# A change to a kernel

A Trainium2 kernel in raw Bass. Each change is traced through the code before it is run; then its result is given, and at the end why.

## The inputs

From the reference program:

~~~python
kernel_name = 'mk_xattn_ffn_d1_seqx_r8_6e47cb'
~~~

The reference program's inputs, by name, type and shape:

~~~text
x: float32 [4, 256, 128]
ctx_1024: float32 [4, 512, 128]
L0_xattn_cos: float32 [512, 32]
L0_xattn_sin: float32 [512, 32]
L0_xattn_ln_lat_g: float32 [128]
L0_xattn_ln_lat_b: float32 [128]
L0_xattn_ln_ctx_g: float32 [128]
L0_xattn_ln_ctx_b: float32 [128]
L0_xattn_Wq: float32 [128, 1024]
L0_xattn_Wkv: float32 [128, 2048]
L0_xattn_Wo: float32 [1024, 128]
L0_xattn_bo: float32 [128]
L0_ffn_gamma1: float32 [128]
L0_ffn_Wq: float32 [128, 128]
L0_ffn_bq: float32 [128]
L0_ffn_Wdown: float32 [128, 64]
L0_ffn_bdown: float32 [64]
L0_ffn_Wup: float32 [64, 256]
L0_ffn_bup: float32 [256]
L0_ffn_Wo: float32 [128, 128]
L0_ffn_bo: float32 [128]
L0_ffn_gamma2: float32 [128]
L0_ffn_Wg: float32 [128, 8]
L0_ffn_bg: float32 [8]
L0_ffn_We: float32 [8, 128, 128]
~~~

## The kernel

This version passes the check below. Parts that the changes do not touch are left out, as marked.

~~~python
import concourse.bass as bass
from concourse import mybir
from contextlib import ExitStack
fp32 = mybir.dt.float32
fp32r = mybir.dt.float32r
ALU = mybir.AluOpType
ACT = mybir.ActivationFunctionType
AX = mybir.AxisListType.X
NB = 4
NT = 256
NS = 512
D = 128
H = 16
DH = 64
HALF = DH // 2
INNER = H * DH
PAIRS = H // 2
NPAIR = NB * PAIRS
TT = NT // 128
SC = NS // 128
LN_EPS = 1e-5
RMS_EPS = 1e-6
SCALE = DH ** -0.5
EXP_LOW = 1.6701700790245659e-05
EXP_HIGH = 59874.141715197818
G = 16
GD = D // G
L = 64
NE = 8
SCALE2 = GD ** -0.5
KV_AHEAD = 2
LAST_SLOT = NPAIR + 2 * PAIRS
POST_STEPS = {
    (1, "a"): "norm0", (1, "b"): "norm1", (1, "c"): "norm2", (2, "a"): "norm3", (2, "b"): "out_proj",
    (3, "c"): "h_T", (4, "a"): "query_down", (4, "b"): "keyval2", (8, "b"): "o_T", (8, "c"): "out_proj2",
    (10, "c"): "h2_T", (11, "a"): "gate", (13, "a"): "moe0", (13, "b"): "moe1", (14, "a"): "moe2", (14, "b"): "moe3",
}
LATE_STEPS = {
    (10, "c"): "o_T", (11, "a"): "out_proj2", (12, "c"): "h2_T", (13, "c"): "gate",
    (15, "a"): "moe0", (15, "b"): "moe1", (15, "c"): "moe2", (16, "a"): "moe3",
}
OWN_STEPS = {
    "weigh_0b": [(7, "early"), (7, "late")], "reduce_0": [(7, "late"), (10, "early")], "reduce_1": [(8, "early"), (10, "early")],
    "mean_square": [(9, 0), (11, 1)], "root_norm": [(10, "first"), (12, "early")],
    "gate_exps": [(11, None), (13, None)], "gates": [(12, "first"), (15, "first")],
    "sum_experts_0": [(14, 0), (16, 0)], "sum_experts_1": [(16, 0), (16, 1)],
}
PREP_STEPS = {(4, "c"): "ctx_T", (5, "c"): "lat_T"}
FIRST_STEPS = [("ctx_T", 0), ("cos_T", 0), ("sin_T", 0), ("lat_T", 0)]
def stands(step, b, slot, place):
    return OWN_STEPS[step][b == NB - 2] == (slot - PAIRS * (b + 1), place)
def side_step(slot, pos):
    for b in range(NB):
        at = (slot - PAIRS * (b + 1), pos)
        name = POST_STEPS.get(at)
        if b == NB - 2 and (at[0] >= 8 or name in LATE_STEPS.values()):
            name = LATE_STEPS.get(at)
        if name:
            return name, b
        name = PREP_STEPS.get((slot - PAIRS * (b - 1), pos)) if b else None
        if name:
            return name, b
    return None
TAIL_BANKS = {
    ("moe1", NB - 2): 1, ("moe3", NB - 2): 1,
    ("norm0", NB - 1): 1, ("norm1", NB - 1): 2, ("norm2", NB - 1): 3, ("norm3", NB - 1): 4, ("out_proj", NB - 1): 5,
    ("h_T", NB - 1): 2, ("query_down", NB - 1): 3, ("keyval2", NB - 1): 4, ("o_T", NB - 1): 2,
    ("out_proj2", NB - 1): 3, ("h2_T", NB - 1): 4, ("gate", NB - 1): 5,
    ("moe0", NB - 1): 0, ("moe1", NB - 1): 1, ("moe2", NB - 1): 2, ("moe3", NB - 1): 3,
}
SIDE_BANKS = 6
def side_order():
    steps = list(FIRST_STEPS)
    for slot in range(-KV_AHEAD, LAST_SLOT):
        for pos in "abc":
            if side_step(slot, pos):
                steps.append(side_step(slot, pos))
    order, used = {}, [0] * SIDE_BANKS
    for step in steps:
        k = TAIL_BANKS.get(step, 0)
        order[step] = (k, used[k])
        used[k] += 1
    return order
SIDE = side_order()
def value_units(slot):
    b, p = divmod(slot, PAIRS)
    if p >= PAIRS - 2 and b + 1 < NB:
        first = 8 * (b + 1) + 2 * (p - (PAIRS - 2))
        return [first, first + 1]
    if 1 <= p <= 4 and 0 <= b < NB:
        return [8 * b + 3 + p]
    return []
def value_units_before(slot):
    return sum(len(value_units(s)) for s in range(-KV_AHEAD, slot))
def xattn_ffn(nc, x, ctx, cos, sin, ln_lat_g, ln_lat_b, ln_ctx_g, ln_ctx_b, Wq, Wkv, Wo, bo,
              gamma1, f_Wq, f_bq, f_Wdown, f_bdown, f_Wup, f_bup, f_Wo, f_bo, gamma2, f_Wg, f_bg, f_We, out):
    es = ExitStack()
    with es:
        def sb(name, shape, dt=fp32):
            return es.enter_context(nc.sbuf_tensor(name, shape, dt))
        def pb(name):
            return es.enter_context(nc.psum_tensor(name, [128, 512], fp32))
        def sem(name):
            return es.enter_context(nc.semaphore(name))
        x_in = sb("x_in", [128, NB * TT, D])
        ctx_in = sb("ctx_in", [128, 2, SC, D])
        cos_in = sb("cos_in", [128, SC, HALF])
        sin_in = sb("sin_in", [128, SC, HALF])
        prod = sb("prod", [128, TT, G * G * GD])
        wk_in, wv_in = (prod[:, 0, i * INNER:(i + 1) * INNER] for i in range(2))
        wq_in = prod[:, 1, 0:INNER]
        trig4 = prod[:, 1, INNER:2 * INNER].rearrange("p (w c r i) -> p w c r i", w=2, c=SC, r=4)
        cosT = sb("cosT", [128, NS])
        sinT = sb("sinT", [128, NS])
        vec = sb("vec", [128, 6])
        CTX_G, CTX_B, LAT_G, LAT_B, GAM1, GAM2 = (vec[:, i:i + 1] for i in range(6))
        bdown_c = sb("bdown_c", [L, 1])
        bo_r = sb("bo_r", [128, D])
        fbo_r = sb("fbo_r", [128, D])
        fbq_r = sb("fbq_r", [128, D])
        fbup_r = sb("fbup_r", [128, 2 * D])
        fbg_r = sb("fbg_r", [128, NE])
        ident = sb("ident", [128, 128])
        sum_rows = sb("sum_rows", [128, 56])
        spread = sb("spread", [128, PAIRS, 128], fp32r)
        wkA = sb("wkA", [128, 2, INNER], fp32r)
        wkB = sb("wkB", [128, 2, INNER], fp32r)
        wqD = sb("wqD", [128, 2, H, 2, DH], fp32r)
        wvS = sb("wvS", [128, 2, INNER], fp32r)
        wo = sb("wo", [128, PAIRS, D])
        fwq = sb("fwq", [128, D])
        fwdown = sb("fwdown", [128, L])
        fwup = sb("fwup", [L, 2 * D])
        fwo = sb("fwo", [128, D])
        fwg = sb("fwg", [128, NE])
        fwe = sb("fwe", [128, NE, D])
        c_stat = sb("c_stat", [128, SC, 6])
        c_mv = sb("c_mv", [128, SC, 2])
        c_rstd = sb("c_rstd", [128, SC])
        ctx_n = sb("ctx_n", [128, SC, D])
        l_stat = sb("l_stat", [128, TT, 6])
        l_mv = sb("l_mv", [128, TT, 2])
        l_rstd = sb("l_rstd", [128, TT])
        lat_2 = sb("lat_2", [128, TT, D])
        ctxT_f = sb("ctxT_f", [128, NS])
        latT_f = sb("latT_f", [128, NT])
        ctxT = sb("ctxT", [128, 2, NS], fp32r)
        latT = sb("latT", [128, 2, NT], fp32r)
        kcos = sb("kcos", [128, 2, NS])
        ksin = sb("ksin", [128, 2, NS])
        krot = sb("krot", [128, 2, NS])
        ks = sb("ks", [128, 3, 2, NS], fp32r)
        qs = sb("qs", [128, 2, 2, 2, NT], fp32r)
        v = sb("v", [128, SC, INNER])
        e = sb("e", [128, 4, SC, NT])
        esum = sb("esum", [128, 4, 2, NT])
        u = sb("u", [128, PAIRS, NT])
        spread_f = u[:, :, 0:128]
        on = sb("on", [128, PAIRS, NT])
        moe = on[:, :, :].rearrange("p g n -> p (g n)").rearrange("p (t e d) -> p t e d", t=TT, e=NE)
        rec = sb("rec", [128, NT])
        recS = sb("recS", [128, 2, NT], fp32r)
        f_stat = sb("f_stat", [128, TT, 6])
        f_mv = sb("f_mv", [128, TT, 2])
        f_rstd = sb("f_rstd", [128, TT])
        xl = sb("xl", [128, 2, TT, D])
        rr1 = sb("rr1", [128, TT])
        ss2 = sb("ss2", [128, TT])
        rr2 = sb("rr2", [128, TT])
        hn = sb("hn", [128, TT, D])
        hT = sb("hT", [128, NT])
        oT = sb("oT", [128, NT])
        hn2 = sb("hn2", [128, TT, D])
        q2 = sb("q2", [128, TT, D])
        dT = sb("dT", [L, NT])
        kv2 = sb("kv2", [128, TT, 2 * D])
        att = sb("att", [128, TT, G, G])
        amax = sb("amax", [128, TT, G])
        aden = sb("aden", [128, TT, G])
        o2 = sb("o2", [128, TT, D])
        h2T = sb("h2T", [128, NT])
        gl = sb("gl", [128, TT, NE])
        gmax = sb("gmax", [128, TT])
        gden = sb("gden", [128, TT])
        gate = sb("gate", [128, TT, NE])
        half_p = sb("half_p", [128, SC])
        sc_bank = [pb(f"sc{i}") for i in range(2)]
        pj_q = pb("pj_q")
        pj_k = [pb(f"pj_k{i}") for i in range(2)]
        pv_bank = pb("pv")
        sum_bank = pb("sums")
        side_banks = [pb("side")] + sc_bank + [pj_q] + pj_k
        ld = {n: sem(f"ld_{n}") for n in ("wk", "trig", "x", "wv", "wq", "bias", "wo", "ffn")}
        ld_ctx = [sem(f"ld_ctx{b}") for b in range(NB)]
        ld_vec = [sem(f"ld_vec{i}") for i in range(6)]
        s_const = sem("s_const")
        s_trig = sem("s_trig")
        s_wkhi = sem("s_wkhi")
        s_wqhi = sem("s_wqhi")
        s_wvhi = sem("s_wvhi")
        s_wk = sem("s_wk")
        s_wq = sem("s_wq")
        s_wv = sem("s_wv")
        s_spread = sem("s_spread")
        s_cstat = sem("s_cstat")
        s_crstd = sem("s_crstd")
        s_ctxn = sem("s_ctxn")
        s_lstat = sem("s_lstat")
# ... lines 209 to 262 left out
        def f(ap):
            return ap.bitcast(fp32)
        block = es.enter_context(nc.Block())
        def made(name, b):
            k, n = SIDE[name, b]
            return s_side[k], n + 1
        def taken(name, b):
            k, n = SIDE[name, b]
            return s_side_free[k], n + 1
        @block.sync
        def _(sp):
# ... lines 274 to 276 left out
            def load_ctx(b):
                if b >= 2:
                    sp.wait_ge(s_ctxn, b - 1)
                sp.dma_start(ctx_in[:, b % 2, :, :], ctx_v[:, SC * b:SC * b + SC, :]).then_inc(ld_ctx[b], 16)
            def load_vec(columns):
                for i in columns:
                    col = (ln_ctx_g, ln_ctx_b, ln_lat_g, ln_lat_b, gamma1, gamma2)[i]
                    sp.dma_start(vec[:, i:i + 1], col.rearrange("(p a) -> p a", a=1)).then_inc(ld_vec[i], 16)
# ... lines 285 to 297 left out
            for dst, row in ((bo_r, bo), (fbo_r, f_bo), (fbq_r, f_bq), (fbup_r, f_bup), (fbg_r, f_bg)):
                sp.dma_start(dst[:, :], row.rearrange("(a n) -> a n", a=1).to_broadcast([128, row.shape[0]]))\
                    .then_inc(ld["bias"], 16)
            for b in range(2, NB):
                load_ctx(b)
            for b in range(NB):
                if b < NB - 1:
                    sp.wait_ge(s_y, TT * (b + 1))
                else:
                    sp.wait_ge(s_mix, TT * NE)
                sp.dma_start(out_v[b], x_in[:, TT * b:TT * b + TT, :]).then_inc(s_out, 16)
            sp.wait_ge(s_out, 16 * NB)
        @block.tensor
        def _(pe):
            def split3(out_ap, w_hi, w_lo, m_hi, m_lo):
                nc.tensor.matmul(out_ap, w_hi, m_hi, start=True, stop=False)
                nc.tensor.matmul(out_ap, w_hi, m_lo, start=False, stop=False)
                return nc.tensor.matmul(out_ap, w_lo, m_hi, start=False, stop=True)
# ... lines 316 to 329 left out
            def queries(j):
                b, p = divmod(j, PAIRS)
                if p == 0:
                    pe.wait_ge(s_latT, b + 1)
                if j == 0:
                    pe.wait_ge(s_wq, 1)
                if j:
                    pe.wait_ge(s_qlo, j)
                for h in range(2):
                    w = wqD[:, :, 2 * p + h, :, :].rearrange("k s t d -> k s (t d)")
                    last = split3(pj_q[:, h * NT:(h + 1) * NT], w[:, 0, :], w[:, 1, :], latT[:, 0, :], latT[:, 1, :])
                last.then_inc(s_qproj, 1)
            def values(n, slot):
                b, unit = divmod(n, 8)
                half, c = divmod(unit, SC)
                if n == 0:
                    pe.wait_ge(s_wv, 1)
                if n >= 2:
                    pe.wait_ge(s_v, n - 1)
                pe.wait_ge(s_kmul, 2 * min(slot + KV_AHEAD + 1, NPAIR))
                rows = slice(128 * c, 128 * c + 128)
                cols = slice(512 * half, 512 * half + 512)
                split3(pj_k[n % 2][:, :], ctxT[:, 0, rows], ctxT[:, 1, rows], wvS[:, 0, cols], wvS[:, 1, cols])\
                    .then_inc(s_vproj, 1)
# ... lines 354 to 367 left out
            def times_values(j):
                b, p = divmod(j, PAIRS)
                pe.wait_ge(s_clip, 2 * j + 2)
                pe.wait_ge(s_v, 8 * b + (4 if p < PAIRS // 2 else 8))
                if j:
                    pe.wait_ge(s_u, j)
                for c in range(SC):
                    for h in range(2):
                        col = 128 * p + DH * h
                        last = nc.tensor.matmul(pv_bank[DH * h:DH * h + DH, 0:NT], v[:, c, col:col + DH],
                                                e[:, (2 * j + h) % 4, c, :], start=(c == 0), stop=(c == SC - 1))
                last.then_inc(s_pv, 1)
            def sums(j):
# ... lines 381 to 384 left out
                else:
                    pe.wait_ge(s_clip, 2 * j + 2)
                    source, chunks = e, SC
                if p == 1 and b:
                    pe.wait_ge(s_rec, b)
                if j == 1:
                    pe.wait_ge(s_const, 2)
                w = sum_rows[:, 24 - 8 * (p // 2):56 - 8 * (p // 2)]
                for c in range(chunks):
                    for g in range(4):
                        last = nc.tensor.matmul(sum_bank[32 * g:32 * g + 32, 0:NT], w,
                                                source[:, (2 * (j - 1) + g) % 4, c, :],
                                                start=(p == 1 and c == 0), stop=(p == PAIRS - 1 and c == chunks - 1))
                last.then_inc(s_sum, 1)
            def transposes(side, tiles):
                for t, tile in enumerate(tiles):
                    last = nc.tensor.transpose(side[:, 128 * t:128 * t + 128], tile, ident[:, :])
                return last
            def side_product(name, b):
                k, n = SIDE[name, b]
                side = side_banks[k]
                source = {"query_down": "h_T", "out_proj2": "o_T",
                          "gate": "h2_T"}.get(name)
                if source:
                    pe.wait_ge(*taken(source, b))
# ... lines 410 to 415 left out
                elif k >= 4:
                    pe.wait_ge(s_kmul, 2 * NPAIR)
                    pe.wait_ge(s_v, 8 * NB)
                if name == "ctx_T":
                    if b == 0:
                        pe.wait_ge(s_const, 1)
                    pe.wait_ge(s_ctxn, b + 1)
                    last = transposes(side, [ctx_n[:, c, :] for c in range(SC)])
                elif name in ("cos_T", "sin_T"):
                    which = int(name == "sin_T")
                    pe.wait_ge(s_trig, 4 * (which + 1))
                    last = transposes(side, [trig4[:, which, c, :, :].rearrange("p r i -> p (r i)") for c in range(SC)])
                elif name == "lat_T":
                    pe.wait_ge(s_latn, b + 1)
                    last = transposes(side, [lat_2[:, t, :] for t in range(TT)])
                elif name.startswith("norm"):
                    if name == "norm0":
                        pe.wait_ge(s_recS, b + 1)
                    if name == "norm0" and b == 0:
                        pe.wait_ge(s_spread, 1)
                    for i in range(2):
# ... lines 437 to 440 left out
                elif name == "out_proj":
                    if b == 0:
                        pe.wait_ge(ld["wo"], 16)
                    for t in range(TT):
                        for p in range(PAIRS):
                            if t == 0 and p % 2 == 0:
                                pe.wait_ge(*taken(f"norm{p // 2}", b))
                            last = nc.tensor.matmul(side[:, t * D:(t + 1) * D], on[:, p, 128 * t:128 * t + 128],
                                                    wo[:, p, :], start=(p == 0), stop=(p == PAIRS - 1))
                elif name == "h_T":
                    pe.wait_ge(s_hn, b + 1)
                    last = transposes(side, [hn[:, t, :] for t in range(TT)])
                elif name == "query_down":
                    if b == 0:
                        pe.wait_ge(ld["ffn"], 16 * 6)
# ... lines 456 to 458 left out
                    last = nc.tensor.matmul(side[0:L, NT:2 * NT], fwdown[:, :], hT[:, :], start=True, stop=True)
                elif name == "keyval2":
                    pe.wait_ge(s_dT, b + 1)
                    for t in range(TT):
                        last = nc.tensor.matmul(side[:, 2 * D * t:2 * D * (t + 1)], dT[:, 128 * t:128 * t + 128],
                                                fwup[:, :], start=True, stop=True)
                elif name == "o_T":
                    pe.wait_ge(s_o2, b + 1)
                    last = transposes(side, [o2[:, t, :] for t in range(TT)])
                elif name == "out_proj2":
                    for t in range(TT):
                        last = nc.tensor.matmul(side[:, t * D:(t + 1) * D], oT[:, 128 * t:128 * t + 128], fwo[:, :],
                                                start=True, stop=True)
                elif name == "h2_T":
                    pe.wait_ge(s_hn2, b + 1)
                    last = transposes(side, [hn2[:, t, :] for t in range(TT)])
                elif name == "gate":
                    for t in range(TT):
                        last = nc.tensor.matmul(side[:, t * NE:(t + 1) * NE], h2T[:, 128 * t:128 * t + 128], fwg[:, :],
# ... lines 478 to 483 left out
            def side_at(slot, pos):
                step = side_step(slot, pos)
                if step:
                    side_product(*step)
            for name, b in FIRST_STEPS:
                side_product(name, b)
            for slot in range(-KV_AHEAD, LAST_SLOT):
# ... lines 491 to 495 left out
                if 0 <= slot + 1 < NPAIR:
                    queries(slot + 1)
                if 2 <= slot <= NPAIR and slot % 2 == 0:
                    sums(slot - 1)
                if 0 <= slot < NPAIR:
# ... lines 501 to 508 left out
        def _(act):
            def own(ins):
                own.n += 1
                ins.then_inc(own_act, 1)
                act.wait_ge(own_act, own.n)
# ... lines 514 to 517 left out
            def key_hi(j):
                act.wait_ge(s_krot, j + 1)
                if j >= 3:
                    act.wait_ge(s_score, 4 * (j - 3) + 4)
                for h in range(2):
                    rows = slice(DH * h, DH * h + DH)
                    nc.scalar.activation(ks[rows, j % 3, h, :], krot[rows, j % 2, :], ACT.Copy).then_inc(s_khi, 1)
            def query_hi(j):
                act.wait_ge(s_qproj, j + 1)
                if j >= 2:
                    act.wait_ge(s_score, 4 * (j - 2) + 4)
                nc.scalar.activation(qs[:, j % 2, 0, :, :].rearrange("p h n -> p (h n)"), pj_q[:, :], ACT.Copy)\
                    .then_inc(s_qhi, 1)
            def value_copy(n):
                b, unit = divmod(n, 8)
                half, c = divmod(unit, SC)
                act.wait_ge(s_vproj, n + 1)
                if b:
                    act.wait_ge(s_pv, PAIRS * (b - 1) + (PAIRS // 2 if half == 0 else PAIRS))
                nc.scalar.activation(v[:, c, 512 * half:512 * half + 512], pj_k[n % 2][:, :], ACT.Copy).then_inc(s_v, 1)
            def exps(j, h):
                for half in range(2):
                    n = 4 * j + 2 * h + half
                    act.wait_ge(s_score, n + 1)
                    if j >= 2 and h == 0 and half == 0:
                        act.wait_ge(s_pv, j - 1)
                        act.wait_ge(s_esum, 2 * (j - 1))
                    nc.scalar.activation(e[:, (2 * j + h) % 4, 2 * half:2 * half + 2, :].rearrange("p c n -> p (c n)"),
                                         sc_bank[n % 2][:, :], ACT.Exp, scale=SCALE).then_inc(s_exp, 1)
            def attention_copy(j):
                act.wait_ge(s_pv, j + 1)
                if j >= PAIRS:
                    act.wait_ge(*taken(f"norm{j % PAIRS // 2}", j // PAIRS - 1))
                nc.scalar.activation(u[:, j % PAIRS, :], pv_bank[:, 0:NT], ACT.Copy).then_inc(s_u, 1)
            def side_taken(slot, pos):
                step = side_step(slot, pos)
                if step:
                    take(*step)
            def take(name, b):
                k = SIDE[name, b][0]
                side, free = side_banks[k], s_side_free[k]
                if name == "ctx_T":
                    act.wait_ge(*made(name, b))
                    if b == 0:
# ... lines 562 to 567 left out
                elif name in ("cos_T", "sin_T"):
                    act.wait_ge(*made(name, b))
                    dst = cosT if name == "cos_T" else sinT
                    nc.scalar.activation(dst[:, :], side[:, :], ACT.Copy).then_inc(free, 1)
                elif name == "lat_T":
                    act.wait_ge(*made(name, b))
                    if b == 0:
# ... lines 575 to 578 left out
                    nc.scalar.activation(latT_f[:, :], side[:, 0:NT], ACT.Identity, scale=LAT_G, bias=LAT_B)\
                        .then_inc(free, 1)
                elif name == "h_T":
                    if b == 0:
                        act.wait_ge(ld_vec[4], 16)
                    act.wait_ge(*made(name, b))
                    nc.scalar.activation(hT[:, :], side[:, 0:NT], ACT.Copy, scale=GAM1).then_inc(free, 1)
                elif name == "query_down":
                    if b == 0:
                        act.wait_ge(ld["bias"], 16 * 6)
                    act.wait_ge(*made(name, b))
                    nc.scalar.activation(dT[:, :], side[0:L, NT:2 * NT], ACT.Identity, bias=bdown_c[:, :])\
                        .then_inc(s_dT, 1)
                elif name == "o_T":
                    act.wait_ge(*made(name, b))
                    nc.scalar.activation(oT[:, :], side[:, 0:NT], ACT.Copy).then_inc(free, 1)
                elif name == "h2_T":
                    if b == 0:
                        act.wait_ge(ld_vec[5], 16)
                    act.wait_ge(*made(name, b))
                    nc.scalar.activation(h2T[:, :], side[:, 0:NT], ACT.Copy, scale=GAM2).then_inc(free, 1)
                elif name.startswith("moe") and b < NB - 1:
                    t, half = divmod(int(name[3]), 2)
                    if name == "moe0":
                        act.wait_ge(s_gate, b + 1)
                    if half == 0 and b:
                        act.wait_ge(s_y, TT * (b - 1) + t + 1)
                    act.wait_ge(*made(name, b))
                    for i in range(4):
                        last = nc.scalar.activation(moe[:, t, 4 * half + i, :], side[:, D * i:D * i + D], ACT.Copy,
                                                    scale=gate[:, t, 4 * half + i:4 * half + i + 1])
                        last.then_inc(free if i == 3 else s_moe, 1)
            act.wait_ge(ld["wk"], 16)
# ... lines 612 to 622 left out
            def second_layer(slot, t):
                for b in range(NB):
                    if slot - PAIRS * (b + 1) == 5 + t:
                        act.wait_ge(s_attm, TT * b + t + 1)
                        a = att[:, t, :, :].rearrange("p h g -> p (h g)")
                        nc.scalar.activation(a, a, ACT.Exp, scale=SCALE2).then_inc(s_atte, 1)
            def gate_exps(slot):
                for b in range(NB):
                    if stands("gate_exps", b, slot, None):
                        act.wait_ge(s_glm, b + 1)
                        a = gl[:, :, :].rearrange("p t n -> p (t n)")
                        nc.scalar.activation(a, a, ACT.Exp).then_inc(s_gle, 1)
            for slot in range(-KV_AHEAD, LAST_SLOT):
# ... lines 636 to 651 left out
                second_layer(slot, 0)
                gate_exps(slot)
        def products(engine, t, hh):
            q_v = q2[:, t, :].rearrange("p (h d) -> p h d", h=G)[:, 8 * hh:8 * hh + 8, :]
            k_v = kv2[:, t, :].rearrange("p (g c) -> p g c", g=G)[:, :, 0:GD]
            return engine.tensor_tensor(
                prod[:, t, 1024 * hh:1024 * hh + 1024].rearrange("p (h g d) -> p h g d", h=G // 2, g=G),
                q_v.unsqueeze(2).to_broadcast([128, G // 2, G, GD]),
                k_v.unsqueeze(1).to_broadcast([128, G // 2, G, GD]), ALU.mult)
        def weighted_values(engine, t, hh):
            v_v = kv2[:, t, :].rearrange("p (g c) -> p c g", g=G)[:, GD:2 * GD, :]
            return engine.tensor_tensor(
                prod[:, t, 1024 * hh:1024 * hh + 1024].rearrange("p (h d g) -> p h d g", h=G // 2, d=GD),
                att[:, t, 8 * hh:8 * hh + 8, :].unsqueeze(2).to_broadcast([128, G // 2, GD, G]),
                v_v.unsqueeze(1).to_broadcast([128, G // 2, GD, G]), ALU.mult)
        @block.vector
        def _(dve):
            def own(ins):
                own.n += 1
                ins.then_inc(own_dve, 1)
                dve.wait_ge(own_dve, own.n)
            own.n = 0
            def split_lo(dst, whole, hi):
                return nc.vector.tensor_tensor(dst, whole, f(hi), ALU.subtract)
            def statistics(mv, stat, tiles):
                for t, tile in enumerate(tiles):
                    last = nc.vector.bn_stats(stat[:, t, :], tile)
                own(last)
                for t in range(len(tiles)):
                    last = nc.vector.bn_aggr(mv[:, t, :], stat[:, t, :])
                return last
            def normalise(dst, src, mv, rstd, n):
                for t in range(n):
                    last = nc.vector.tensor_scalar(dst[:, t, :], src[:, t, :], mv[:, t, 0:1], rstd[:, t:t + 1],
                                                   ALU.subtract, ALU.mult)
                return last
            def ctx_statistics(b):
                dve.wait_ge(ld_ctx[b], 16)
                statistics(c_mv, c_stat, [ctx_in[:, b % 2, c, :] for c in range(SC)]).then_inc(s_cstat, 1)
            def ctx_normalise(b):
                dve.wait_ge(s_crstd, b + 1)
                if b:
                    dve.wait_ge(*made("ctx_T", b - 1))
                normalise(ctx_n, ctx_in[:, b % 2, :, :], c_mv, c_rstd, SC).then_inc(s_ctxn, 1)
            def tokens_statistics(b):
                if b == 0:
                    dve.wait_ge(ld["x"], 16)
                statistics(l_mv, l_stat, [x_in[:, TT * b + t, :] for t in range(TT)]).then_inc(s_lstat, 1)
            def tokens_normalise(b):
                dve.wait_ge(s_lrstd, b + 1)
                if b:
                    dve.wait_ge(*made("lat_T", b - 1))
                normalise(lat_2, x_in[:, TT * b:TT * b + TT, :], l_mv, l_rstd, TT).then_inc(s_latn, 1)
            def split_ctxT(b):
                dve.wait_ge(*taken("ctx_T", b))
                if b:
                    dve.wait_ge(s_kproj, 2 * PAIRS * b)
                    dve.wait_ge(s_vproj, 8 * b)
                own(nc.vector.tensor_copy(ctxT[:, 0, :], ctxT_f[:, :]))
                split_lo(ctxT[:, 1, :], ctxT_f[:, :], ctxT[:, 0, :]).then_inc(s_ctxT, 1)
            def split_latT(b):
                dve.wait_ge(*taken("lat_T", b))
                if b:
                    dve.wait_ge(s_qproj, PAIRS * b)
                own(nc.vector.tensor_copy(latT[:, 0, :], latT_f[:, :]))
                split_lo(latT[:, 1, :], latT_f[:, :], latT[:, 0, :]).then_inc(s_latT, 1)
            def key_products(j):
                if j == 0:
                    dve.wait_ge(*taken("sin_T", 0))
                if j >= 2:
                    dve.wait_ge(s_krot, j - 1)
                for i, (dst, bank, trig) in enumerate(((kcos, pj_k[0], cosT), (ksin, pj_k[1], sinT))):
                    dve.wait_ge(s_kproj, 2 * j + i + 1)
                    nc.vector.tensor_tensor(dst[:, j % 2, :], bank[:, :], trig[:, :], ALU.mult).then_inc(s_kmul, 1)
            def key_lo(j):
                for h in range(2):
                    dve.wait_ge(s_khi, 2 * j + h + 1)
                    own_rows = slice(DH * h, DH * h + DH)
                    other = slice(DH * (1 - h), DH * (1 - h) + DH)
                    split_lo(ks[other, j % 3, h, :], krot[own_rows, j % 2, :], ks[own_rows, j % 3, h, :])\
                        .then_inc(s_klo, 1)
            def query_lo(j):
                dve.wait_ge(s_qhi, j + 1)
                split_lo(qs[:, j % 2, 1, :, :].rearrange("p h n -> p (h n)"), pj_q[:, :],
                         qs[:, j % 2, 0, :, :].rearrange("p h n -> p (h n)")).then_inc(s_qlo, 1)
            def clip(j, h):
                dve.wait_ge(s_exp, 4 * j + 2 * h + 2)
                a = e[:, (2 * j + h) % 4, :, :].rearrange("p c n -> p (c n)")
                nc.vector.tensor_scalar(a, a, EXP_LOW, EXP_HIGH, ALU.max, ALU.min).then_inc(s_clip, 1)
            def reciprocals(b):
                dve.wait_ge(s_sum, PAIRS // 2 * (b + 1))
                nc.vector.reciprocal(rec[:, :], sum_bank[:, 0:NT]).then_inc(s_rec, 1)
                dve.wait_ge(s_rec, b + 1)
                own(nc.vector.tensor_copy(recS[:, 0, :], rec[:, :]))
                split_lo(recS[:, 1, :], rec[:, :], recS[:, 0, :]).then_inc(s_recS, 1)
            def tokens(b):
                return x_in[:, TT * b:TT * b + TT, :]
            def side_taken(slot, pos):
                step = side_step(slot, pos)
                if step and step[0] != "out_proj":
                    take(*step)
            def flat(ap):
                return ap.rearrange("p t n -> p (t n)")
            def twice(row):
                return row[:, :].unsqueeze(1).to_broadcast([128, TT, row.shape[1]])
            def square_sums(ss, src):
                for t in range(TT):
                    last = nc.vector.tensor_tensor_reduce(out=hn2[:, t, :], in0=src[:, t, :], in1=src[:, t, :], scale=1.0,
                                                          scalar=0.0, op0=ALU.mult, op1=ALU.add,
                                                          accum_out=ss[:, t:t + 1])
                return last
            def take(name, b):
                k = SIDE[name, b][0]
                side, free = side_banks[k], s_side_free[k]
                if name.startswith("norm"):
                    i = int(name[4])
                    dve.wait_ge(s_u, PAIRS * b + 2 * i + 2)
                    if i == 0 and b:
                        dve.wait_ge(*made("out_proj", b - 1))
                    if i == 0 and b >= 2:
                        dve.wait_ge(s_y, TT * (b - 1))
                    dve.wait_ge(*made(name, b))
                    nc.vector.tensor_tensor(flat(on[:, 2 * i:2 * i + 2, :]), flat(u[:, 2 * i:2 * i + 2, :]),
                                            side[:, :], ALU.mult).then_inc(free, 1)
                elif name == "out_proj":
                    dve.wait_ge(s_xb, b + 1)
                    dve.wait_ge(*made(name, b))
                    nc.vector.tensor_tensor(flat(tokens(b)), side[:, 0:NT], flat(tokens(b)), ALU.add)\
                        .then_inc(free, 1)
                elif name == "query_down":
                    if b == 0:
                        dve.wait_ge(ld["bias"], 16 * 6)
                    if b:
                        dve.wait_ge(s_prod, b)
                    dve.wait_ge(s_dT, b + 1)
                    nc.vector.tensor_tensor(q2[:, :, :], side[:, 0:NT].rearrange("p (t n) -> p t n", t=TT),
                                            twice(fbq_r), ALU.add).then_inc(free, 1)
                elif name == "keyval2":
                    if b:
                        dve.wait_ge(s_prod2, b)
                    dve.wait_ge(*made(name, b))
                    nc.vector.tensor_tensor(kv2[:, :, :], side[:, :].rearrange("p (t n) -> p t n", t=TT),
                                            twice(fbup_r), ALU.add).then_inc(free, 1)
                    dve.wait_ge(*taken(name, b))
                elif name == "out_proj2":
                    dve.wait_ge(s_xlb, b + 1)
                    dve.wait_ge(*made(name, b))
                    nc.vector.tensor_tensor(flat(xl[:, b % 2, :, :]), side[:, 0:NT], flat(xl[:, b % 2, :, :]), ALU.add)\
                        .then_inc(free, 1)
                    dve.wait_ge(*taken(name, b))
                    square_sums(ss2, xl[:, b % 2, :, :]).then_inc(s_ss2, 1)
                elif name == "gate":
                    dve.wait_ge(*made(name, b))
                    nc.vector.tensor_tensor(gl[:, :, :], side[:, 0:TT * NE].rearrange("p (t n) -> p t n", t=TT),
                                            twice(fbg_r), ALU.add).then_inc(free, 1)
                    dve.wait_ge(*taken(name, b))
                    own(nc.vector.tensor_reduce(gmax[:, :], gl[:, :, :], AX, ALU.max))
                    nc.vector.tensor_tensor(gl[:, :, :], gl[:, :, :],
                                            gmax[:, :].unsqueeze(2).to_broadcast([128, TT, NE]),
                                            ALU.subtract).then_inc(s_glm, 1)
            def gates(b):
                dve.wait_ge(s_gle, b + 1)
                own(nc.vector.tensor_reduce(gden[:, :], gl[:, :, :], AX, ALU.add))
                own(nc.vector.reciprocal(gden[:, :], gden[:, :]))
                nc.vector.tensor_tensor(gate[:, :, :], gl[:, :, :], gden[:, :].unsqueeze(2).to_broadcast([128, TT, NE]),
                                        ALU.mult).then_inc(s_gate, 1)
            def sum_logits(t, hh):
                pr = prod[:, t, 1024 * hh:1024 * hh + 1024].rearrange("p (h g d) -> p h g d", h=G // 2, g=G)
                return nc.vector.tensor_reduce(att[:, t, 8 * hh:8 * hh + 8, :], pr, AX, ALU.add)
            def less_maximum(t):
                own(nc.vector.tensor_reduce(amax[:, t, :], att[:, t, :, :], AX, ALU.max))
                nc.vector.tensor_tensor(att[:, t, :, :], att[:, t, :, :],
                                        amax[:, t, :].unsqueeze(2).to_broadcast([128, G, G]),
                                        ALU.subtract).then_inc(s_attm, 1)
            def weight_sums(b, t):
                dve.wait_ge(s_atte, TT * b + t + 1)
                own(nc.vector.tensor_reduce(aden[:, t, :], att[:, t, :, :], AX, ALU.add))
                own(nc.vector.reciprocal(aden[:, t, :], aden[:, t, :]))
            def reduce_outputs(t):
                o_t = o2[:, t, :].rearrange("p (h d) -> p h d", h=G)
                for hh in range(2):
                    pr = prod[:, t, 1024 * hh:1024 * hh + 1024].rearrange("p (h d g) -> p h d g", h=G // 2, d=GD)
                    last = nc.vector.tensor_reduce(o_t[:, 8 * hh:8 * hh + 8, :], pr, AX, ALU.add)
                own(last)
                return nc.vector.tensor_tensor(o_t, o_t, aden[:, t, :].unsqueeze(2).to_broadcast([128, G, GD]),
                                               ALU.mult)
            def layer_norm_statistics(b):
                dve.wait_ge(*taken("out_proj", b))
                statistics(f_mv, f_stat, [tokens(b)[:, t, :] for t in range(TT)]).then_inc(s_fstat, 1)
            def layer_norm(b):
                dve.wait_ge(s_rr1, b + 1)
                normalise(hn, tokens(b), f_mv, rr1, TT).then_inc(s_hn, 1)
                if b >= 2:
                    dve.wait_ge(s_x23, b - 1)
                dve.wait_ge(s_frstd, b + 1)
                normalise(xl[:, b % 2, :, :], tokens(b), f_mv, f_rstd, TT).then_inc(s_xl, 1)
            def root_norm(b):
                dve.wait_ge(s_rr2, b + 1)
                for t in range(TT):
                    last = nc.vector.tensor_scalar(hn2[:, t, :], xl[:, b % 2, t, :], rr2[:, t:t + 1], None, ALU.mult)
                last.then_inc(s_hn2, 1)
            def mix_experts(b):
                dve.wait_ge(s_x23, b + 1)
                dve.wait_ge(s_gate, b + 1)
                for i in range(NE):
                    for t in range(TT):
                        if i % 4 == 0:
                            dve.wait_ge(*made(f"moe{2 * t + i // 4}", b))
                        if i:
                            dve.wait_ge(s_mix, TT * (i - 1) + t + 1)
                        side = side_banks[SIDE[f"moe{2 * t + i // 4}", b][0]]
                        row = x_in[:, TT * b + t, :]
                        nc.vector.scalar_tensor_tensor(row, side[:, D * (i % 4):D * (i % 4) + D],
                                                       gate[:, t, i:i + 1], row, ALU.mult, ALU.add).then_inc(s_mix, 1)
            def second_layer(slot, when):
                for b in range(NB):
                    r = slot - PAIRS * (b + 1)
                    if (r, when) == (0, "late"):
                        reciprocals(b)
                    if (r, when) == (2, "end"):
                        layer_norm_statistics(b)
                    if (r, when) == (3, "mid"):
                        layer_norm(b)
                    if (r, when) == (4, "end"):
                        for hh in range(2):
                            last = products(nc.vector, 0, hh)
                        own(last)
                    if (r, when) == (5, "early"):
                        sum_logits(0, 0)
                    if (r, when) == (5, "late"):
                        own(sum_logits(0, 1))
                        less_maximum(0)
                    if (r, when) == (6, "early"):
                        dve.wait_ge(s_prod, b + 1)
                        sum_logits(1, 0)
                        own(sum_logits(1, 1))
                        less_maximum(1)
                    if (r, when) == (6, "late"):
                        weight_sums(b, 0)
                        weighted_values(nc.vector, 0, 0)
                    if stands("weigh_0b", b, slot, when):
                        own(weighted_values(nc.vector, 0, 1))
                        weight_sums(b, 1)
                    if stands("reduce_0", b, slot, when):
                        reduce_outputs(0)
                    if stands("reduce_1", b, slot, when):
                        dve.wait_ge(s_prod2, b + 1)
                        reduce_outputs(1).then_inc(s_o2, 1)
                    if stands("root_norm", b, slot, when):
                        root_norm(b)
                    if stands("gates", b, slot, when):
                        gates(b)
                    if (r, when) == (13, "late") and b == NB - 1:
                        mix_experts(b)
            ctx_statistics(0)
            dve.wait_ge(ld["trig"], 32)
            for r in range(4):
                nc.vector.tensor_copy(trig4[:, 0, :, r, :], cos_in[:, :, :]).then_inc(s_trig, 1)
            ctx_normalise(0)
            for r in range(4):
                nc.vector.tensor_scalar(trig4[:, 1, :, r, :], sin_in[:, :, :], -1.0 if r % 2 == 0 else 1.0,
                                        None, ALU.mult).then_inc(s_trig, 1)
            tokens_statistics(0)
            dve.wait_ge(s_wkhi, 1)
            own(split_lo(wkA[:, 1, :], wk_in, wkA[:, 0, :]))
            split_ctxT(0)
            for s in range(2):
                src = f(wkA[:, s, :]).rearrange("k (h t i) -> k h t i", t=2, i=HALF)
                dst = wkB[:, s, :].rearrange("k (h t i) -> k h t i", t=2, i=HALF)
                for t in range(2):
                    last = nc.vector.tensor_copy(dst[:, :, t, :], src[:, :, 1 - t, :])
            last.then_inc(s_wk, 1)
            tokens_normalise(0)
            dve.wait_ge(s_wqhi, 2)
            wq_v = wq_in.rearrange("k (h d) -> k h d", h=H)
            own(split_lo(wqD[:, 1, :, 0, :], wq_v, wqD[:, 0, :, 0, :]))
            nc.vector.tensor_copy(wqD[:, 1, :, 1, :], f(wqD[:, 1, :, 0, :])).then_inc(s_wq, 1)
            split_latT(0)
            for slot in range(-KV_AHEAD, LAST_SLOT):
                b, p = divmod(slot, PAIRS)
                more = 0 <= b < NB - 1
                if slot + KV_AHEAD < NPAIR:
                    key_products(slot + KV_AHEAD)
                if more and p == 5:
                    split_ctxT(b + 1)
                second_layer(slot, "first")
                if slot == 0:
                    dve.wait_ge(s_const, 3)
                    nc.vector.tensor_copy(spread[:, :, :], spread_f[:, :, :]).then_inc(s_spread, 1)
                if 0 <= slot < NPAIR:
                    clip(slot, 0)
                side_taken(slot, "a")
                second_layer(slot, "early")
                if 0 <= slot + 1 < NPAIR:
                    query_lo(slot + 1)
                if more and p == 6:
                    split_latT(b + 1)
                if 0 <= slot + 1 < NPAIR:
                    key_lo(slot + 1)
                second_layer(slot, "mid")
                if 0 <= slot < NPAIR:
                    clip(slot, 1)
                second_layer(slot, "late")
                side_taken(slot, "b")
                if more:
                    if p == 1:
                        ctx_statistics(b + 1)
                        tokens_statistics(b + 1)
                    if p == 2:
                        ctx_normalise(b + 1)
                        tokens_normalise(b + 1)
                if p == 2 and 1 <= b <= NB:
                    take("out_proj", b - 1)
                side_taken(slot, "c")
                second_layer(slot, "end")
        @block.gpsimd
        def _(pool):
            def own(ins):
                own.n += 1
                ins.then_inc(own_pool, 1)
                pool.wait_ge(own_pool, own.n)
            own.n = 0
            def inverse_root(dst, var, eps):
                own(nc.gpsimd.tensor_scalar_add(dst, var, eps))
                return nc.gpsimd.tensor_tensor(dst, dst, half_p[:, 0:dst.shape[1]], ALU.pow)
            def ctx_rstd(b):
                pool.wait_ge(s_cstat, b + 1)
                inverse_root(c_rstd[:, :], c_mv[:, :, 1], LN_EPS).then_inc(s_crstd, 1)
            def two_norms(dst, var, eps):
                own(nc.gpsimd.tensor_scalar(dst, var, 1.0 + eps, LN_EPS * eps, ALU.mult, ALU.add))
                return nc.gpsimd.tensor_tensor(dst, dst, half_p[:, 0:dst.shape[1]], ALU.pow)
            def tokens_rstd(b):
                pool.wait_ge(s_lstat, b + 1)
                two_norms(l_rstd[:, :], l_mv[:, :, 1], LN_EPS).then_inc(s_lrstd, 1)
            def mean_square_root(dst, ss):
                own(nc.gpsimd.tensor_scalar(dst[:, :], ss[:, :], 1.0 / D, RMS_EPS, ALU.mult, ALU.add))
                return nc.gpsimd.tensor_tensor(dst[:, :], dst[:, :], half_p[:, 0:TT], ALU.pow)
            nc.gpsimd.memset(half_p[:, :], -0.5)
            own(nc.gpsimd.memset(ident[:, :], 0.0))
            nc.gpsimd.affine_select(out=ident[:, :], in_=ident[:, :], compare_op=ALU.not_equal, fill=1.0, base=0,
                                    pattern=[[-1, 128]], channel_multiplier=1).then_inc(s_const, 1)
            own(nc.gpsimd.memset(sum_rows[:, :], 0.0))
            nc.gpsimd.memset(sum_rows[:, 24:32], 1.0).then_inc(s_const, 1)
            own(nc.gpsimd.memset(spread_f[:, :, :], 0.0))
            sp_v = spread_f[:, :, :].rearrange("k (i q) (h c) -> k i q h c", q=2, h=2)
            nc.gpsimd.affine_select(out=sp_v, in_=sp_v, compare_op=ALU.not_equal, fill=1.0, base=0,
                                    pattern=[[-8, PAIRS // 2], [-64, 2], [-32, 2], [0, DH]], channel_multiplier=1)\
                .then_inc(s_const, 1)
            ctx_rstd(0)
            tokens_rstd(0)
            pool.wait_ge(s_wvhi, 1)
            nc.gpsimd.tensor_tensor(wvS[:, 1, :], wv_in, f(wvS[:, 0, :]), ALU.subtract).then_inc(s_wv, 1)
            def rotate(j):
                pool.wait_ge(s_kmul, 2 * j + 2)
                if j >= 2:
                    pool.wait_ge(s_klo, 2 * (j - 1))
                nc.gpsimd.tensor_tensor(krot[:, j % 2, :], kcos[:, j % 2, :], ksin[:, j % 2, :], ALU.add)\
                    .then_inc(s_krot, 1)
            def chunk_sums(j, h):
                n = 2 * j + h
                pool.wait_ge(s_clip, n + 1)
                if j >= 2 and h == 0:
                    pool.wait_ge(s_sum, j // 2)
                nc.gpsimd.tensor_tensor(esum[:, n % 4, :, :], e[:, n % 4, 0:2, :], e[:, n % 4, 2:4, :], ALU.add)\
                    .then_inc(s_esum, 1)
            def sum_experts(b, t):
                pool.wait_ge(*taken(f"moe{2 * t + 1}", b))
                pool.wait_ge(s_moe, 6 * (TT * b + t + 1))
                n = NE
                while n > 1:
                    n //= 2
                    own(nc.gpsimd.tensor_tensor(moe[:, t, 0:n, :], moe[:, t, 0:n, :], moe[:, t, n:2 * n, :], ALU.add))
                nc.gpsimd.tensor_tensor(x_in[:, TT * b + t, :], x_in[:, TT * b + t, :], moe[:, t, 0, :], ALU.add)\
                    .then_inc(s_y, 1)
            def second_layer(slot, part):
                for b in range(NB):
                    r = slot - PAIRS * (b + 1)
                    if (r, part) == (1, 0):
                        if b == 0:
                            pool.wait_ge(ld["bias"], 16 * 6)
                        pool.wait_ge(s_latn, b + 1)
                        tokens = x_in[:, TT * b:TT * b + TT, :]
                        nc.gpsimd.tensor_tensor(tokens, tokens, bo_r[:, :].unsqueeze(1).to_broadcast([128, TT, D]),
                                                ALU.add).then_inc(s_xb, 1)
                    if (r, part) == (3, -1):
                        pool.wait_ge(s_fstat, b + 1)
                        two_norms(rr1[:, :], f_mv[:, :, 1], RMS_EPS).then_inc(s_rr1, 1)
                        inverse_root(f_rstd[:, :], f_mv[:, :, 1], LN_EPS).then_inc(s_frstd, 1)
                    if (r, part) == (3, 1):
                        pool.wait_ge(s_xl, b + 1)
                        nc.gpsimd.tensor_tensor(xl[:, b % 2, :, :], xl[:, b % 2, :, :],
                                                fbo_r[:, :].unsqueeze(1).to_broadcast([128, TT, D]), ALU.add)\
                            .then_inc(s_xlb, 1)
                    if r == 5 and part >= 0:
                        if part == 0:
                            pool.wait_ge(*taken("keyval2", b))
                        last = products(nc.gpsimd, 1, part)
                        if part == 1:
                            last.then_inc(s_prod, 1)
                    if (r, part) in ((6, 1), (7, 0)):
                        if r == 6:
                            pool.wait_ge(s_atte, TT * b + 2)
                        last = weighted_values(nc.gpsimd, 1, r - 6)
                        if r == 7:
                            last.then_inc(s_prod2, 1)
                    if stands("mean_square", b, slot, part):
                        pool.wait_ge(s_ss2, b + 1)
                        mean_square_root(rr2, ss2).then_inc(s_rr2, 1)
                        tokens = x_in[:, TT * b:TT * b + TT, :]
                        nc.gpsimd.tensor_tensor(tokens, tokens, xl[:, b % 2, :, :], ALU.add).then_inc(s_x23, 1)
                    for t in range(TT):
                        if b < NB - 1 and stands(f"sum_experts_{t}", b, slot, part):
                            pool.wait_ge(s_x23, b + 1)
                            sum_experts(b, t)
            for slot in range(-KV_AHEAD, LAST_SLOT):
# ... lines 1067 to 1075 left out
                second_layer(slot, 1)
                if 0 <= b < NB - 1:
                    if p == 1:
                        ctx_rstd(b + 1)
                        tokens_rstd(b + 1)
_INS = ['x', 'ctx_1024', 'L0_xattn_cos', 'L0_xattn_sin', 'L0_xattn_ln_lat_g', 'L0_xattn_ln_lat_b',
# ... lines 1082 to 1084 left out
_OUTS = [((4, 256, 128), 'float32')]
def kernel(**inputs):
# ... lines 1087 to 1092 left out
    for name in _INS:
        a = _np.ascontiguousarray(inputs[name])
        arrays[f"in_{name}_dram"] = a
        args.append(nc.dram_tensor(f"in_{name}_dram", a.shape, _mybir.dt.from_np(a.dtype), kind="ExternalInput").ap())
    for i, (shape, dtype) in enumerate(_OUTS):
        dt = _mybir.dt.from_np(_np.dtype(dtype))
        args.append(nc.dram_tensor(f"out_{i}_dram", shape, dt, kind="ExternalOutput").ap())
# ... lines 1100 to 1104 left out
~~~

## The check

Each version is built for the chip and then run in the instruction-level simulator with its race detector on. The run must end, and the outputs must be finite and agree with the reference within bounds. A version can fail by a data race, a semaphore race, a deadlock, NaN or inf, wrong values, a read of memory that it has not written, or a refusal by the build. The simulator fills memory that was never written with NaN and refuses most reads of bytes that still belong to an earlier tile.

## Change 1, to the kernel above

~~~diff
--- before.py
+++ after.py
@@ -32,20 +32,20 @@
 LAST_SLOT = NPAIR + 2 * PAIRS
 POST_STEPS = {
     (1, "a"): "norm0", (1, "b"): "norm1", (1, "c"): "norm2", (2, "a"): "norm3", (2, "b"): "out_proj",
-    (3, "c"): "h_T", (4, "a"): "query_down", (4, "b"): "keyval2", (8, "b"): "o_T", (8, "c"): "out_proj2",
-    (10, "c"): "h2_T", (11, "a"): "gate", (13, "a"): "moe0", (13, "b"): "moe1", (14, "a"): "moe2", (14, "b"): "moe3",
+    (3, "c"): "h_T", (4, "b"): "query_down", (4, "c"): "keyval2", (11, "b"): "o_T", (12, "a"): "out_proj2",
+    (13, "a"): "h2_T", (13, "b"): "gate", (14, "a"): "moe0", (14, "b"): "moe1", (14, "c"): "moe2", (15, "a"): "moe3",
 }
 LATE_STEPS = {
-    (10, "c"): "o_T", (11, "a"): "out_proj2", (12, "c"): "h2_T", (13, "c"): "gate",
+    (10, "c"): "o_T", (11, "a"): "out_proj2", (13, "a"): "h2_T", (13, "c"): "gate",
     (15, "a"): "moe0", (15, "b"): "moe1", (15, "c"): "moe2", (16, "a"): "moe3",
 }
 OWN_STEPS = {
-    "weigh_0b": [(7, "early"), (7, "late")], "reduce_0": [(7, "late"), (10, "early")], "reduce_1": [(8, "early"), (10, "early")],
-    "mean_square": [(9, 0), (11, 1)], "root_norm": [(10, "first"), (12, "early")],
-    "gate_exps": [(11, None), (13, None)], "gates": [(12, "first"), (15, "first")],
-    "sum_experts_0": [(14, 0), (16, 0)], "sum_experts_1": [(16, 0), (16, 1)],
+    "weigh_0b": [(7, "early"), (7, "late")], "reduce_0": [(10, "late"), (10, "early")],
+    "reduce_1": [(11, "early"), (10, "early")], "mean_square": [(12, 1), (11, 1)],
+    "root_norm": [(13, "first"), (12, "early")], "gate_exps": [(13, None), (13, None)],
+    "gates": [(14, "first"), (15, "first")], "sum_experts_0": [(15, 0), (16, 0)], "sum_experts_1": [(16, 0), (16, 1)],
 }
-PREP_STEPS = {(4, "c"): "ctx_T", (5, "c"): "lat_T"}
+PREP_STEPS = {(3, "a"): "ctx_T", (5, "c"): "lat_T"}
 FIRST_STEPS = [("ctx_T", 0), ("cos_T", 0), ("sin_T", 0), ("lat_T", 0)]
 def stands(step, b, slot, place):
     return OWN_STEPS[step][b == NB - 2] == (slot - PAIRS * (b + 1), place)
@@ -901,7 +901,7 @@
                         root_norm(b)
                     if stands("gates", b, slot, when):
                         gates(b)
-                    if (r, when) == (13, "late") and b == NB - 1:
+                    if (r, when) == (15, "end") and b == NB - 1:
                         mix_experts(b)
             ctx_statistics(0)
             dve.wait_ge(ld["trig"], 32)
~~~

### Trace

1. The hunks, in order.
- `POST_STEPS`: for b = 0, 1, 3, query_down and keyval2 go to (4,b) and (4,c). o_T goes to (11,b), out_proj2 to (12,a), h2_T to (13,a), gate to (13,b), moe0–2 to (14,a/b/c) and moe3 to (15,a). The r < 8 entries also serve b = 2. This touches the PSUM side banks, `s_side` and `s_side_free`.
- `LATE_STEPS` (b = 2): h2_T goes from (12,c) to (13,a).
- `OWN_STEPS`, first column: reduce_0 (10,late), reduce_1 (11,early), mean_square (12,1), root_norm (13,first), gate_exps (13), gates (14,first), sums (15,0) and (16,0). This touches prod, aden, o2, rr2, xl, hn2, gl, gate and moe.
- `PREP_STEPS`: ctx_T goes from (4,c) to (3,a), touching ctxT_f.
- `mix_experts` for b = 3 goes from (13,late) to (15,end).

2. Does any position now hold two steps, so that `side_step` drops one? Taken modulo 8, the positions are:
- 1a, 1b, 1c, 2a, 2b for the norms and out_proj;
- 3a ctx_T, 3b o_T, 3c h_T;
- 4a out_proj2, 4b query_down, 4c keyval2;
- 5a h2_T, 5b gate, 5c lat_T;
- 6a, 6b, 6c, 7a for the experts.

All are distinct. Late steps of b = 2 fall at slots 34c, 35a, 37a, 37c, 39a, 39b, 39c and 40a. Batch 3 uses 33a–c, 34a, 34b, 35c, 36b, 36c, 43b, 44a and later, so there is no clash. The last step is moe3 of b = 3 at slot 47, and `LAST_SLOT` is 48, so it is reached.

3. Bank order: `SIDE` is recomputed from the same tables, so `made` and `taken` follow. Bank 1 serves norm0(3) at 33a, moe1(2) at 39b, moe3(2) at 40a and moe1(3) at 46b. Bank 0 ends with moe2(2) at 39c, then moe0(3) at 46a. Only b = 3 expert banks are never freed, and each is the last use of its bank.

4. ctx_T(b) at slot 8(b-1)+3, a. `pe.wait_ge(s_ctxn, b + 1)` needs `ctx_normalise(b)`, which VectorE issues at slot 8(b-1)+2. The old ctxT_f was read by `split_ctxT(b-1)`, at slot 8(b-2)+5 or in the prologue. That read precedes `ctx_normalise(b)` on the strict-FIFO VectorE queue, and the transpose waits for that normalise. The new contents are read at p = 5 behind `taken("ctx_T", b)`. Closed.

5. query_down at b and keyval2 at c, slots 12, 20, 28, 36. VectorE takes both before "end", where `products(nc.vector, 0, hh)` reads q2 and kv2. `dve.wait_ge(*taken(name, b))` stands between. VectorE at "b" waits `s_dT` from ScalarE's take at "b". Nothing printed on ScalarE for that slot needs VectorE work later than `clip(slot, 1)`, which comes before "b". kv2 reuse waits `s_prod2 >= b`; that increment falls at r = 7 of the previous batch, relative slot -1 here. Closed.

6. prod and aden live longer. For b = 0, reduce_0 reads prod[:,0] at slot 18 late and reduce_1 reads prod[:,1] at slot 19 early. Batch 1 writes prod[:,0] at slot 20 end, on VectorE itself, after reduce_outputs' `own(last)`. GpSimd writes prod[:,1] at slot 21 behind `taken("keyval2", 1)`. That increment comes from VectorE at slot 20c, after the `own` wait inside reduce_1 at slot 19. For b = 1 the slots are 26, 27, 28, 29. Batch 2 reduces at 34, before batch 3's products at 36. aden of the next batch is first rewritten at r = 14, after both reads. att is rewritten at r = 13, after reduce_1 has waited `s_prod2 >= b + 1`. Closed.

7. o2: o_T at (11,b) waits `s_o2`, incremented at (11,early), just after side_taken "a". The old norm1 at (1,b) already depended on VectorE's "a" take in the same slot. "Early" adds only `s_prod2`, met since r = 7, so there is no cycle. The next overwrite of o2 at r = 18 comes after VectorE waited `made("out_proj2", b)` at r = 12, which TensorE issues after the o_T transposes.

8. Statistics chain: out_proj2 is taken at 12a and gives `s_ss2`. GpSimd at (12,1) gives `s_rr2`. root_norm at (13,first) gives `s_hn2`, then h2_T runs at (13,a), gate at (13,b), gate_exps at the end of 13 and gates at (14,first). GpSimd at (12,1) needs only work up to slot 12. rr2 of b = 2 (slot 35) follows root_norm(1) at 29; b = 3 (slot 44) follows root_norm(2) at 36. `layer_norm(b)` waits `s_x23 >= b - 1`: for b = 3 at slot 35 this is 2, reached at slot 28. hn2 scratch for batch 2 at slot 35 follows VectorE's `made("gate", 1)` at slot 29.

9. Can h2_T at (13,a) deadlock in slots 21 and 29? It waits for VectorE's "first" in the same slot. That follows `key_products(slot + 2)` and, at p = 5, `split_ctxT`. These need keys(slot+2) on TensorE. If keys stood after side "a", there would be a cycle. The TensorE loop's opening lines are left out, so its position is not printed. `values` waits `s_kmul` for slot + 2, so keys stands before values. VectorE's loop also opens with the key products. split_ctxT's other wait, `s_vproj` of 8(b+1), is met by the value unit at p = 4. No printed line closes a cycle; this stays the open risk.

10. moe0 at (14,a) on ScalarE waits `s_gate` from VectorE's (14,first). That needs `s_gle`, from the end of ScalarE slot 13, plus key products of the same slot. No printed wait there needs ScalarE work after its "a". gate is rewritten only after the next batch's gate_exps, which follows the moe steps on ScalarE's FIFO.

11. moe aliases on. Batch 0 writes moe at slots 22–23 after out_proj(1) at 18b on bank 0, ordered by `made("moe0", 0)`. Its sums stand at 23 and 24. norm0(2) at slot 25 waits `s_y >= 2`. Batch 1 writes at 30–31 and sums at 31 and 32, and norm0(3) at 33 waits `s_y >= 4`. Batch 2 writes at 39–40 and sums at 40. `s_moe` gains 6 per t, in order. GpSimd's (15,0) needs moe1 at 14b, and (16,0) needs moe3 at 15a. Closed.

12. Batch 3 end: gates at slot 46, experts at 46a–47a, `mix_experts` at 47 end behind `made(...)`, `s_x23 >= 4` (slot 44) and `s_gate >= 4`. The store waits `s_mix` of 16, which 8 × 2 operations reach. Batch 2's h2_T at 37a follows root_norm at slot 36 early, and its gate at 37c precedes gate_exps at the end of 37.

13. Weighing: every moved producer still precedes its consumer, and each lengthened buffer life ends before the next write. The riskiest access is the late read of prod[:,1], closed by `pool.wait_ge(*taken("keyval2", b))`. The remaining doubt is a deadlock at h2_T in slot 21, should keys follow side "a" on TensorE. The forecast is a pass.

Verdict before the run: it passes the check (chance of passing: 85 in 100).

### Result

The version passed the check.

## Why change 1 passed

A near version deadlocked:

~~~text
DeadlockException: Deadlock detected!
simulate(): machine quiescent with 6 timeline(s) still parked — deadlock:
  Core 0: DVE waits for an instruction of its own.
  Core 0: DVE is stuck at I-4234 (EventSemaphore, just before kernel.py:864): s_gate (Sem188) is 3 and must be >= 4. DVE I-4279 (TensorTensor, kernel.py:816) would add 1, but comes 24 instructions after this wait, on the same engine.
  Core 0: SP is stuck at I-88 (DMACopy, kernel.py:308): s_mix (Sem185) is 0 and must be >= 16. DVE I-4235 (TensorScalarPtr, kernel.py:864) would add 1, but comes 1 instruction after I-4234, where DVE is stuck; 15 more instructions would add to it.
[cut]
~~~

From that version to this one:

~~~diff
--- before.py
+++ after.py
@@ -902,5 +902,5 @@
                     if stands("gates", b, slot, when):
                         gates(b)
-                    if (r, when) == (13, "late") and b == NB - 1:
+                    if (r, when) == (15, "end") and b == NB - 1:
                         mix_experts(b)
             ctx_statistics(0)
~~~

For b = 3 the change moves `"gates"` from (12, "first") to (14, "first"), that is from slot 44 to slot 46. `mix_experts(b)` waits `dve.wait_ge(s_gate, b + 1)`, and `gates(b)` gives the only increment of `s_gate`, both on VectorE. One in-order queue cannot pass its own wait, so `gates(3)` must be issued before `mix_experts(3)`. This rule comes from the code's waits and the message.

The passing kernel had slot 44 against slot 45 late. The near version kept `(r, when) == (13, "late")`, slot 45, ahead of gates at slot 46. The message says exactly that: `s_gate` is 3 and must be >= 4, and the increment, I-4279, comes 24 instructions after the wait "on the same engine". SP then waits for `s_mix` >= 16, still at 0, because the first mixing instruction, I-4235, stands right behind the stuck I-4234.

`if (r, when) == (15, "end") and b == NB - 1:` puts the mixing at slot 47, after gates at 46 and after the last expert product, moe3 at 47a. Eight experts times two tiles give the 16 increments that the store needs. The simulator pass settles nothing about the chip.

The trace in hindsight. The forecast was right. Step 12 decided it: "gates at slot 46" and "`mix_experts` at 47 end". It did not spell out that the old place, slot 45 late, would have stood before gates on the same queue, and step 13 ranked the prod read as riskiest instead.

Step 9 is false in part: for slots 21 and 29 it says "at p = 5, `split_ctxT`". At slot 29 b is 3, `more` is false, and no split runs; only slot 21 has it.

Step 9 rested on the left-out opening of the TensorE loop. Step 7's remark that norm1 "already depended on VectorE's "a" take" rests on side_product's left-out bank waits. The result settles step 9's doubt in the simulator: no cycle closes at h2_T.

To carry over. When a table change moves a producer step to a later slot, check every consumer placed by its own hard-coded slot, above all one that waits on the same engine's queue for that producer.
